# A change to a kernel

A Trainium2 kernel in Tile. Each change is traced through the code before it is run; then its result is given, and at the end why.

## The reference

~~~python
import numpy as np
import jax
import jax.numpy as jnp
def _softmax(x, axis=-1):
    return jax.nn.softmax(x, axis=axis)
def _gelu(x):
    return jax.nn.gelu(x, approximate=True)
def _silu(x):
    return jax.nn.silu(x)
def _sigmoid(x):
    return jax.nn.sigmoid(x)
def _layernorm(x, axis=-1, eps=1e-05):
    m = jnp.mean(x, axis=axis, keepdims=True)
    v = jnp.var(x, axis=axis, keepdims=True)
    return (x - m) / jnp.sqrt(v + eps)
def _scatter_add(tgt, idx, src, axis=0):
    return tgt.at[idx].add(src)
def _segment_sum(src, seg, n):
    return jax.ops.segment_sum(src, seg, n)
kernel_name = 'mk_gnn_ffn_d1_gnn_r8_8e7c6c'
def setup_inputs(seed: int=0):
    np.random.seed(seed)
    _w = jnp.asarray
    def _rec_inputs():
        import jax
        import jax.numpy as jnp
        _gk = jax.random.key(seed)
        x = -0.0002117 + 1 * jax.random.normal(jax.random.fold_in(_gk, 1), (6250, 256), jnp.float32)
        src = jax.random.randint(jax.random.fold_in(_gk, 2), (100000,), 0, 6250, jnp.int32)
        dst = jnp.minimum((6250 * jax.random.uniform(jax.random.fold_in(_gk, 3), (100000,)) ** 2.0).astype(jnp.int32), 49999)
        _o = jnp.argsort(dst, stable=True)
        src = src[_o]
        dst = dst[_o]
        edge_attr_2 = jax.random.uniform(jax.random.fold_in(_gk, 11), (100000, 2), jnp.float32, 0.0, 1)
        return (x, src, dst, edge_attr_2)
    x, src, dst, edge_attr_2 = _rec_inputs()
    def _L0_gnn_setup():
        import jax, jax.numpy as jnp
        import numpy as np
        N_NODES = 12500
        N_EDGES = 200000
        IN_FEATS = 256
        OUT_FEATS = 64
        NUM_HEADS = 4
        key = jax.random.key(seed)
        k_h, k_adj, k_dir, k_wf, k_wr, k_af = jax.random.split(key, 6)
        h = jax.random.normal(k_h, (N_NODES, IN_FEATS), dtype=jnp.float32)
        adj = jax.random.randint(k_adj, (2, N_EDGES), 0, N_NODES, dtype=jnp.int64)
        bit = jax.random.randint(k_dir, (N_EDGES,), 0, 2).astype(jnp.float32)
        direction = jnp.stack([bit, 1.0 - bit], axis=1)
        s_w = float(np.sqrt(6.0 / (IN_FEATS + OUT_FEATS)))
        s_a = float(np.sqrt(6.0 / (NUM_HEADS + OUT_FEATS)))
        W_forward = jax.random.uniform(k_wf, (OUT_FEATS, IN_FEATS), jnp.float32, -s_w, s_w)
        W_reverse = jax.random.uniform(k_wr, (OUT_FEATS, IN_FEATS), jnp.float32, -s_w, s_w)
        attn_forward = jax.random.uniform(k_af, (1, NUM_HEADS, OUT_FEATS), jnp.float32, -s_a, s_a)
        return {'h': h, 'adj': adj, 'direction': direction, 'W_forward': W_forward, 'W_reverse': W_reverse, 'attn_forward': attn_forward}
    _L0_gnn_all = _L0_gnn_setup()
    _L0_gnn_in = {k: v for k, v in _L0_gnn_all.items() if k in ('W_forward', 'W_reverse', 'attn_forward')}
    del _L0_gnn_all
    def _L0_ffn_setup():
        import math
        import jax, jax.numpy as jnp
        import numpy as np
        CAPACITY_FACTOR = 1.25
        key = jax.random.key(seed)
        ks = jax.random.split(key, 5)
        B, L, D, F, E = (8, 1024, 256, 1024, 8)
        h = jax.random.normal(ks[0], (B, L, D), dtype=jnp.float32)
        gate_w = jax.random.normal(ks[1], (D, E), dtype=jnp.float32) * 0.02
        gate_b = jnp.zeros((E,), dtype=jnp.float32)
        w1 = jax.random.normal(ks[2], (E, D, F), dtype=jnp.float32) * (1.0 / math.sqrt(D))
        b1 = jnp.zeros((E, F), dtype=jnp.float32)
        w2 = jax.random.normal(ks[3], (E, F, D), dtype=jnp.float32) * (1.0 / math.sqrt(F))
        b2 = jnp.zeros((E, D), dtype=jnp.float32)
        return {'h': h, 'gate_w': gate_w, 'gate_b': gate_b, 'w1': w1, 'b1': b1, 'w2': w2, 'b2': b2}
    _L0_ffn_all = _L0_ffn_setup()
    _L0_ffn_in = {k: v for k, v in _L0_ffn_all.items() if k in ('gate_w', 'gate_b', 'w1', 'b1', 'w2', 'b2')}
    del _L0_ffn_all
    return {'x': x, 'src': src, 'dst': dst, 'edge_attr_2': edge_attr_2, 'L0_gnn_W_forward': _L0_gnn_in['W_forward'], 'L0_gnn_W_reverse': _L0_gnn_in['W_reverse'], 'L0_gnn_attn_forward': _L0_gnn_in['attn_forward'], 'L0_ffn_gate_w': _L0_ffn_in['gate_w'], 'L0_ffn_gate_b': _L0_ffn_in['gate_b'], 'L0_ffn_w1': _L0_ffn_in['w1'], 'L0_ffn_b1': _L0_ffn_in['b1'], 'L0_ffn_w2': _L0_ffn_in['w2'], 'L0_ffn_b2': _L0_ffn_in['b2']}
def reference(x, src, dst, edge_attr_2, L0_gnn_W_forward, L0_gnn_W_reverse, L0_gnn_attn_forward, L0_ffn_gate_w, L0_ffn_gate_b, L0_ffn_w1, L0_ffn_b1, L0_ffn_w2, L0_ffn_b2):
    import jax
    import jax.numpy as jnp
    def _L0_gnn_ref(h, adj, direction, W_forward, W_reverse, attn_forward):
        import jax, jax.numpy as jnp
        import numpy as np
        N_NODES = 12500
        N_EDGES = 200000
        IN_FEATS = 256
        OUT_FEATS = 64
        NUM_HEADS = 4
        N = h.shape[0]
        H = attn_forward.shape[1]
        h_fwd = h @ W_forward.T
        h_rev = h @ W_reverse.T
        src, dst = (adj[0], adj[1])
        messages = h_fwd[src] * direction[:, 0:1] + h_rev[src] * direction[:, 1:2]
        scores = jnp.einsum('ef,hf->eh', messages, attn_forward[0])
        scores = jax.nn.leaky_relu(scores, negative_slope=0.2)
        exp_scores = jnp.exp(scores - scores.max(axis=0, keepdims=True))
        sum_exp = jax.ops.segment_sum(exp_scores, dst, num_segments=N)
        norm = exp_scores / (sum_exp[dst] + 1e-10)
        outs = [jax.ops.segment_sum(messages * norm[:, hd:hd + 1], dst, num_segments=N) for hd in range(H)]
        out = jnp.stack(outs, axis=1)
        return out.reshape(N, -1)
    def _L0_ffn_ref(h, gate_w, gate_b, w1, b1, w2, b2):
        import math
        import jax, jax.numpy as jnp
        import numpy as np
        CAPACITY_FACTOR = 1.25
        B, L, D = h.shape
        E = gate_w.shape[1]
        T = B * L
        C = max(1, math.ceil(CAPACITY_FACTOR * T / E))
        x = h.reshape(T, D)
        logits = x @ gate_w + gate_b
        probs = jax.nn.softmax(logits, axis=-1)
        idx = jnp.argmax(probs, axis=-1)
        prb = jnp.take_along_axis(probs, idx[:, None], axis=1)[:, 0]
        one_hot = jax.nn.one_hot(idx, E, dtype=jnp.float32)
        pos = (jnp.cumsum(one_hot, axis=0) * one_hot).sum(-1).astype(jnp.int32) - 1
        kept = pos < C
        pos_safe = jnp.where(kept, pos, C)
        buf = jnp.zeros((E, C, D), dtype=h.dtype).at[idx, pos_safe].set(x, mode='drop')
        hmid = jax.nn.relu(jnp.einsum('ecd,edf->ecf', buf, w1) + b1[:, None, :])
        ybuf = jnp.einsum('ecf,efd->ecd', hmid, w2) + b2[:, None, :]
        pos_g = jnp.minimum(pos, C - 1)
        y_tok = ybuf[idx, pos_g] * (prb * kept)[:, None]
        y = y_tok.reshape(B, L, D)
        y = jnp.nan_to_num(y, nan=0.0, posinf=10000.0, neginf=-10000.0)
        return y
    edge_index = jnp.stack([src, dst])
    x = x + _L0_gnn_ref(_layernorm(x, axis=-1), edge_index, edge_attr_2, L0_gnn_W_forward, L0_gnn_W_reverse, L0_gnn_attn_forward)
    x = x + _L0_ffn_ref(_layernorm(x, axis=-1)[None], L0_ffn_gate_w, L0_ffn_gate_b, L0_ffn_w1, L0_ffn_b1, L0_ffn_w2, L0_ffn_b2)[0]
    return x
~~~

## The kernel

This version passes the check below. Parts that the changes do not touch are left out, as marked.

~~~python
from contextlib import ExitStack
import concourse.bass as bass
import concourse.tile as tile
from concourse import mybir
from concourse._compat import with_exitstack
from concourse.masks import make_identity
F32 = mybir.dt.float32
I32 = mybir.dt.int32
AF = mybir.ActivationFunctionType
OP = mybir.AluOpType
AX = mybir.AxisListType
P = 128
# ... lines 13 to 31 left out
):
    nc = tc.nc
    N, D = x.shape
    NE = src.shape[0]
    _, H, O = attn.shape
    E, _, FF = w1.shape
    DC, FC = D // P, FF // P
    EPS = 1e-5
    CAP = max(1, -((-5 * N) // (4 * E)))
    CH = 7
    NT = -(-N // P)
    NCK = NT // CH
# ... lines 44 to 53 left out
    ACC = H * O + H
# ... lines 55 to 57 left out
    NSLOT = E * CAP
    const = ctx.enter_context(tc.tile_pool(name="const", bufs=1))
    wpool = ctx.enter_context(tc.tile_pool(name="wexp", bufs=2))
    dram = ctx.enter_context(tc.tile_pool(name="dram", bufs=1, space=bass.MemoryType.DRAM))
    ident = const.tile([P, P], F32, name="ident")
    make_identity(nc, ident)
    before = const.tile([P, P], F32, name="before")
# ... lines 65 to 75 left out
    zeros = const.tile([P, 1024], F32, name="zeros")
# ... lines 77 to 79 left out
    nc.gpsimd.affine_select(out=big, in_=big, compare_op=OP.is_gt, fill=-1e30, base=P - 1,
                            pattern=[[0, 1]], channel_multiplier=-1)
    node_tab = dram.tile([N, ROW], F32, name="node_tab")
    tabs = [dram.tile([TROWS, ACC], F32, name=f"tab{k}") for k in range(NTAB)]
    buf = dram.tile([NSLOT + NT * P, D], F32, name="buf")
    ybuf = dram.tile([NSLOT + 1, D], F32, name="ybuf")
# ... lines 86 to 92 left out
    def load_nodes(t, c):
        r0 = c * CH * P
# ... lines 95 to 98 left out
        r1 = (NT - 1) * P
        nc.sync.dma_start(t[:, :CH - 1, :], x[r0:r1, :].rearrange("(n p) d -> p n d", p=P))
        nc.sync.dma_start(t[:LAST, CH - 1, :], x[r1:N, :])
    def store_nodes(to, t, c):
        r0 = c * CH * P
# ... lines 104 to 106 left out
        r1 = (NT - 1) * P
# ... lines 108 to 129 left out
    with tc.tile_pool(name="p1", bufs=2) as p1, \
            tc.tile_pool(name="ps1", bufs=2, space=bass.MemoryType.PSUM) as ps1:
# ... lines 132 to 166 left out
    ep = edges.enter_context(tc.tile_pool(name="edges", bufs=1))
# ... lines 168 to 187 left out
    nc.gpsimd.iota(tri, pattern=[[0, 1]], base=TRASH, channel_multiplier=1)
# ... lines 189 to 196 left out
    with tc.tile_pool(name="p2", bufs=4) as p2:
        for g, (j0, j1) in enumerate(groups):
            n = j1 - j0
            gt = p2.tile([P, G, ROW], F32, name="gt")
            for j in range(j0, j1):
                nc.gpsimd.indirect_dma_start(
                    out=gt[:, j - j0, :], out_offset=None, in_=node_tab,
                    in_offset=bass.IndirectOffsetOnAxis(ap=srci[:, j:j + 1], axis=0))
# ... lines 205 to 218 left out
    with tc.tile_pool(name="p3", bufs=2) as p3, \
            tc.tile_pool(name="ps3", bufs=2, space=bass.MemoryType.PSUM) as ps3:
# ... lines 221 to 227 left out
        for g, (j0, j1) in enumerate(groups):
# ... lines 229 to 264 left out
            for i in range(n):
# ... lines 266 to 269 left out
                nc.gpsimd.indirect_dma_start(
                    out=tabs[(j0 + i) % NTAB],
                    out_offset=bass.IndirectOffsetOnAxis(ap=idx[:, i:i + 1], axis=0),
                    in_=r, in_offset=None, compute_op=OP.add)
    edges.close()
    late = ctx.enter_context(tc.tile_pool(name="late", bufs=1))
    x2 = [late.tile([P, CH, D], F32, name=f"x2_{c}") for c in range(NCK)]
# ... lines 277 to 284 left out
    nc.sync.dma_start(gb, bass.AP(tensor=gate_b.tensor, offset=gate_b.offset, ap=[[0, P], [1, E]]))
# ... lines 286 to 289 left out
    base = late.tile([P, E], F32, name="base")
    nc.vector.tensor_scalar(base, rank, -float(CAP), float(CAP * E), op0=OP.mult, op1=OP.add)
    ij = late.tile([P, NT], I32, name="ij")
    nc.gpsimd.iota(ij, pattern=[[P, NT]], base=NSLOT, channel_multiplier=1)
    own = late.tile([P, NT], F32, name="own")
# ... lines 295 to 298 left out
    with tc.tile_pool(name="p4", bufs=2) as p4, \
            tc.tile_pool(name="ps4", bufs=2, space=bass.MemoryType.PSUM) as ps4:
        for c in range(NCK):
            n0, n1 = c * CH, (c + 1) * CH
            r0 = n0 * P
# ... lines 304 to 318 left out
            h = p4.tile([P, CH, D], F32, name="h2", bufs=3)
# ... lines 320 to 342 left out
            prob = p4.tile([P, CH], F32, name="prob")
# ... lines 344 to 360 left out
            has = p4.tile([P, CH], F32, name="has")
# ... lines 362 to 370 left out
            for n in range(CH):
                put = nc.gpsimd.indirect_dma_start(
                    out=buf,
                    out_offset=bass.IndirectOffsetOnAxis(ap=to_put[:, n0 + n:n0 + n + 1], axis=0),
# ... lines 375 to 378 left out
    with tc.tile_pool(name="p5", bufs=2) as p5, \
            tc.tile_pool(name="ps5", bufs=2, space=bass.MemoryType.PSUM) as ps5:
# ... lines 381 to 387 left out
        nc.sync.dma_start(b2b, bass.AP(tensor=b2.tensor, offset=b2.offset, ap=[[0, P], [D, E], [1, D]]))
        half = -(-CAP // 2)
        spans = [(0, half), (half, CAP)]
        rows = [(r, min(r + P, CAP)) for r in range(0, CAP, P)]
        for e in range(E):
# ... lines 393 to 397 left out
            for q in range(0, len(rows), 2):
                pt = ps5.tile([P, DC, 2 * P], F32, name="pt5")
                for i, (a, b) in enumerate(rows[q:q + 2]):
                    xe = p5.tile([P, D], F32, name="xe", bufs=8)
# ... lines 402 to 420 left out
                py = ps5.tile([P, D], F32, name="py")
# ... lines 422 to 431 left out
    with tc.tile_pool(name="p6", bufs=2) as p6:
        for c in range(NCK):
            t = p6.tile([P, CH, D], F32, name="yt")
            for n in range(CH):
                j = c * CH + n
                yg = p6.tile([P, D], F32, name="yg", bufs=4)
                nc.gpsimd.indirect_dma_start(
                    out=yg, out_offset=None, in_=ybuf,
                    in_offset=bass.IndirectOffsetOnAxis(ap=to_get[:, j:j + 1], axis=0))
                nc.scalar.activation(t[:, n, :], yg, AF.Copy, scale=weight[:, j:j + 1])
            fin = p6.tile([P, CH, D], I32, name="fin")
# ... lines 443 to 466 left out
):
    nc = tc.nc
    N, D = x.shape
    NE = src.shape[0]
    _, H, O = attn.shape
    E, _, FF = w1.shape
    DC, FC = D // P, FF // P
    EPS = 1e-5
    CAP = max(1, -((-5 * N) // (4 * E)))
    CH = 7
    NT = -(-N // P)
    NCK = NT // CH
# ... lines 479 to 482 left out
    ACC = H * O + H
    ET = -(-NE // P)
    EFULL = NE // P
    EREST = NE - EFULL * P
    EB = -(-ET // P)
    GB = 12
    def tiles_of(n, sign):
        u = (n / N) ** 0.5
# ... lines 491 to 500 left out
    TROWS = N + P - 1
    PASS = (256, 256, 256, 256)
    NP = len(PASS)
    SM = max(PASS)
    OFF = [sum(PASS[:p]) for p in range(NP + 1)]
    TOT = OFF[NP]
    NSLOT = E * TOT
    CK = 4
    chunks = [list(range(t, min(t + CK, NT))) for t in range(1, NT, CK)] + [[0]]
# ... lines 510 to 512 left out
    flags = ctx.enter_context(tc.tile_pool(name="flags", bufs=1))
    bad_i = flags.tile([1, 1], I32, name="bad_i")
    dram = ctx.enter_context(tc.tile_pool(name="dram", bufs=1, space=bass.MemoryType.DRAM))
    node_tab = dram.tile([N, ROW], F32, name="node_tab")
# ... lines 517 to 523 stand in the diff
    wpool = fast.enter_context(tc.tile_pool(name="wexp", bufs=2))
    ident = const.tile([P, P], F32, name="ident")
    make_identity(nc, ident)
    upto = const.tile([P, P], F32, name="upto")
    nc.gpsimd.memset(upto, 1.0)
    nc.gpsimd.affine_select(out=upto, in_=upto, compare_op=OP.is_ge, fill=0.0, base=0,
                            pattern=[[1, P]], channel_multiplier=-1)
    first_row = const.tile([P, P], F32, name="first_row")
    nc.gpsimd.memset(first_row, 1.0)
    nc.gpsimd.affine_select(out=first_row, in_=first_row, compare_op=OP.is_ge, fill=0.0, base=0,
                            pattern=[[0, P]], channel_multiplier=-1)
# ... lines 535 to 538 left out
    zeros = const.tile([P, 1024], F32, name="zeros")
    nc.vector.memset(zeros, 0.0)
    no_edge = const.tile([P, 1], F32, name="no_edge")
    nc.gpsimd.memset(no_edge, 0.0)
    nc.gpsimd.affine_select(out=no_edge, in_=no_edge, compare_op=OP.is_ge, fill=-1e30,
                            base=EREST - 1, pattern=[[0, 1]], channel_multiplier=-1)
    iq = const.tile([P, P], I32, name="iq")
    nc.gpsimd.iota(iq, pattern=[[1, P]], base=0, channel_multiplier=0)
    lane = const.tile([P, P], F32, name="lane")
    nc.vector.tensor_copy(lane, iq)
    def load_nodes(t, tiles):
        n, r0 = len(tiles), tiles[0] * P
        if tiles[-1] < NT - 1:
            nc.sync.dma_start(t, x[r0:r0 + n * P, :].rearrange("(n p) d -> p n d", p=P))
            return
        nc.vector.memset(t[96:P, n - 1, :], 0.0)
        r1 = (NT - 1) * P
        nc.sync.dma_start(t[:, :n - 1, :], x[r0:r1, :].rearrange("(n p) d -> p n d", p=P))
        nc.sync.dma_start(t[:LAST, n - 1, :], x[r1:N, :])
    def store_nodes(to, t, tiles):
        n, r0 = len(tiles), tiles[0] * P
# ... lines 560 to 562 left out
        r1 = (NT - 1) * P
# ... lines 564 to 588 left out
    with tc.tile_pool(name="p1", bufs=2) as p1, \
            tc.tile_pool(name="ps1", bufs=2, space=bass.MemoryType.PSUM) as ps1:
# ... lines 591 to 607 left out
        for c in range(NCK):
            xt = p1.tile([P, CH, D], F32, name="xt", bufs=3)
            tiles = list(range(c * CH, (c + 1) * CH))
# ... lines 611 to 623 left out
    ep = edges.enter_context(tc.tile_pool(name="edges", bufs=1))
# ... lines 625 to 635 left out
    with tc.tile_pool(name="pi", bufs=1) as pi, \
            tc.tile_pool(name="psi", bufs=2, space=bass.MemoryType.PSUM) as psi:
# ... lines 638 to 668 left out
    with tc.tile_pool(name="psf", bufs=1, space=bass.MemoryType.PSUM) as psf:
# ... lines 670 to 686 left out
    for tile_, g0, g1 in lasts:
        nc.vector.tensor_tensor(carry_from[:, g0:g1], tile_, high[:, g0:g1], OP.is_equal)
    base_f = pp.tile([1, NG], F32, name="base_f")
    nc.vector.tensor_scalar(base_f, begin[0:1, :], 0.0, float(N - 1), op0=OP.max, op1=OP.min)
    nc.vector.tensor_copy(base_i, base_f)
    t0 = pp.tile([P, ET], F32, name="t0")
    nc.vector.tensor_scalar(t0[:, 0:HEAD], local[:, 0:HEAD], float(P - 1), None, op0=OP.subtract)
# ... lines 694 to 699 left out
    nc.vector.tensor_scalar(wrong[:, 2:3], wrong[:, 2:3], float(WROWS), None, op0=OP.is_gt)
# ... lines 701 to 705 left out
    nc.vector.tensor_scalar(wrong[0:1, 4:5], wrong[0:1, 4:5], 0.0, None, op0=OP.is_le)
    nc.vector.tensor_scalar(wrong[:, 5:6], starts[:, 0:1], float(P - 1), None, op0=OP.is_gt)
    ready = []
    nr = 0
    for tiles in chunks[:-1]:
        top = min((tiles[-1] + 1) * P, N)
        g = next((g for g, (i0, i1) in enumerate(groups) if i0 >= tiles_of(top, 1)), NG)
        if g < NG:
            nc.vector.tensor_scalar(t0[:, nr:nr + 1], starts[:, g:g + 1], float(top), None, op0=OP.is_lt)
            nr += 1
# ... lines 716 to 723 stand in the diff
    order = [(i, min(i + GB, TOP)) for i in range(HEAD, TOP, GB)]
    if TOP < ET:
        order.append((TOP, ET))
# ... lines 727 to 735 left out
    nc.scalar.dma_start(gb, bass.AP(tensor=gate_b.tensor, offset=gate_b.offset, ap=[[0, P], [1, E]]))
    b2b = ep.tile([P, E, D], F32, name="b2b")
    nc.scalar.dma_start(b2b, bass.AP(tensor=b2.tensor, offset=b2.offset, ap=[[0, P], [D, E], [1, D]]))
    b1t = ep.tile([P, E * FC], F32, name="b1t")
    with tc.tile_pool(name="pb1", bufs=1) as pb1, \
            tc.tile_pool(name="psb", bufs=1, space=bass.MemoryType.PSUM) as psb:
        b1n = pb1.tile([E * FC, P], F32, name="b1n")
# ... lines 743 to 746 left out
        ii = pb1.tile([P, NT], I32, name="ii")
        nc.gpsimd.iota(ii[:, :E], pattern=[[-1, E]], base=E, channel_multiplier=0)
        rank = ep.tile([P, E], F32, name="rank")
# ... lines 750 to 755 stand in the diff
        nc.vector.tensor_scalar(valid, own, float(NSLOT + N), None, op0=OP.is_lt)
    base = ep.tile([P, E], F32, name="base")
    nc.vector.tensor_scalar(base, rank, -float(TOT), float(TOT * E), op0=OP.mult, op1=OP.add)
    carry = ep.tile([P, E], F32, name="carry")
    nc.vector.memset(carry, 0.0)
# ... lines 761 to 766 stand in the diff
    place = ep.tile([P, NT], F32, name="place")
    prob = ep.tile([P, NT], F32, name="prob")
    slot = ep.tile([P, NT], F32, name="slot")
    weight = ep.tile([P, NT], F32, name="weight")
    to_get = ep.tile([P, NT], I32, name="to_get")
    to_put = ep.tile([P, NT], I32, name="to_put")
    tinies = ep.tile([P, len(chunks), H], F32, name="tinies")
# ... lines 774 to 783 stand in the diff
        def turn(b, k0, k1):
            o = P + H + b % 2 * (2 + H) * GB
            return fixed[:, o + k0 * GB:o + k1 * GB]
# ... lines 787 to 791 left out
        def term(to, nb, got):
            top = p4.tile([P, H], F32, name="top_s")
# ... lines 794 to 796 left out
            over = p4.tile([P, H], F32, name="over_s", bufs=2)
            nc.vector.tensor_reduce(over, pm, AX.X, OP.max)
            nc.vector.tensor_sub(over, over, shift)
            nc.vector.tensor_scalar(to, over, SPREAD, None, op0=OP.min)
            nc.scalar.activation(to, to, AF.Exp)
            yield 0.0
            nc.vector.tensor_scalar(to, to, 1e-10, None, op0=OP.mult)
            got.append(over)
        gts, vs = {}, {}
        pool_work = []
        def gathers(b):
            i0, i1 = order[b]
            gts[b] = p2.tile([P, GB, ROW], F32, name="gt", bufs=3)
            for i in range(i0, i1):
                nc.gpsimd.indirect_dma_start(
                    out=gts[b][:, i - i0, :], out_offset=None, in_=node_tab,
                    in_offset=bass.IndirectOffsetOnAxis(ap=srci[:, i:i + 1], axis=0))
                if (i - i0) % 2 == 1 and pool_work:
                    pool_work.pop(0)()
# ... lines 816 to 860 left out
        taken = {"released": 0, "passes": 0, "before": None, "pv": None}
        def windows(b, half):
# ... lines 863 to 874 left out
            if a0 == g0:
                taken["pv"] = ps2.tile([P, ACC], F32, name="pv", bufs=2)
            pv = taken["pv"]
            for i in range(a0, a1):
                if g and i == g1 - 1:
                    nc.tensor.matmul(pv[0:1, :], carry_from[:, g - 1:g], taken["before"], start=False, stop=False)
# ... lines 881 to 883 left out
            r = p2.tile([P, ACC], F32, name="r", bufs=3)
            nc.scalar.copy(r, pv)
            if g is None:
                nc.sync.dma_start(sums_b, r)
                return
            row = nc.values_load(base_i[0:1, g:g + 1], engines=(mybir.EngineType.SP,), min_val=0,
                                 max_val=N - 1, skip_runtime_bounds_check_because="clamped")
            nr = P if g == NG - 1 else WROWS
            nc.sync.dma_start(sums[bass.ds(row, nr), :], r[:nr, :])
            taken["before"] = vl if a1 == i1 else v[:, a1 - 1 - i0, :]
        def wide(a, k):
            return a.unsqueeze(2).to_broadcast([P, k, E])
        def every(a, k):
            return a.unsqueeze(1).to_broadcast([P, k, E])
        def route(c, p):
# ... lines 899 to 905 stand in the diff
            if n0 == 0:
                part_b = p4.tile([P, 1, ACC], F32, name="part_b")
                nc.sync.dma_start(part_b, sums_b[0:P, :].rearrange("(n p) a -> p n a", p=P))
# ... lines 909 to 913 left out
            den = p4.tile([P, CK, H], F32, name="den")[:, :k, :]
            nc.vector.tensor_scalar(den, part[:, :, H * O:ACC], 0.0, 3e38, op0=OP.is_equal, op1=OP.mult)
# ... lines 916 to 919 left out
            attn_out = part[:, :, 0:H * O].rearrange("p n (h o) -> p n h o", h=H)
            nc.vector.tensor_mul(attn_out, attn_out, den.unsqueeze(3).to_broadcast([P, k, H, O]))
            nc.vector.tensor_add(x2, x2, part[:, :, 0:H * O])
# ... lines 923 to 929 stand in the diff
                kk = min(2, k - n)
                pt = ps2.tile([P, 2, DC, P], F32, name="pt", tag="acc", bufs=3)
                for q in range(kk):
                    for d in range(DC):
                        nc.tensor.transpose(pt[:, q, d, :], h[:, n + q, d * P:(d + 1) * P], ident)
                ht = p4.tile([P, 2, DC, P], F32, name="ht", bufs=2)
                nc.scalar.copy(ht[:, :kk], pt[:, :kk])
                hts.append(ht)
            yield 0.43 * k
            pl = ps2.tile([P, CK, E], F32, name="pl", tag="acc", bufs=3)
# ... lines 940 to 944 left out
            lg = p4.tile([P, CK, E], F32, name="lg")[:, :k, :]
            nc.vector.tensor_add(lg, pl[:, :k, :], every(gb, k))
            top = p4.tile([P, CK], F32, name="top")[:, :k]
            nc.vector.tensor_reduce(top, lg, AX.X, OP.max)
            hot = hots[:, n0:n1, :]
            nc.vector.tensor_tensor(hot, lg, wide(top, k), OP.is_equal)
            nc.vector.tensor_mul(hot, hot, every(rank, k))
            first = p4.tile([P, CK], F32, name="first")[:, :k]
            nc.vector.tensor_reduce(first, hot, AX.X, OP.max)
            nc.vector.tensor_tensor(hot, hot, wide(first, k), OP.is_equal)
            if n1 == NT:
                nc.vector.tensor_mul(hot, hot, wide(valid[:, n0:n1], k))
            nc.vector.tensor_sub(lg, lg, wide(top, k))
            ex = p4.tile([P, CK, E], F32, name="ex")[:, :k, :]
            nc.scalar.activation(ex, lg, AF.Exp)
            pre = ps2.tile([P, 2, CK, E], F32, name="pre", tag="acc", bufs=3)
# ... lines 961 to 963 left out
            cum = p4.tile([P, CK, E], F32, name="cum")[:, :k, :]
            if n0 == 0:
                nc.vector.tensor_scalar(carry, carry, float(CAP), None, op0=OP.min)
                nc.vector.tensor_copy(head_n, pre[:, 1, 0, :])
# ... lines 968 to 970 left out
            nc.vector.tensor_add(cum, cum, pre[:, 0, :k])
            nc.vector.tensor_mul(cum, cum, hot)
# ... lines 973 to 978 stand in the diff
            has = p4.tile([P, CK], F32, name="has")[:, :k]
            if n0 == 0:
                nc.vector.tensor_copy(has, valid[:, n0:n1])
            else:
                nc.vector.scalar_tensor_tensor(has, place[:, n0:n1], float(CAP), valid[:, n0:n1],
                                               op0=OP.is_le, op1=OP.mult)
            tmp = p4.tile([P, CK], F32, name="tmp")[:, :k]
            nc.vector.tensor_sub(tmp, slot[:, n0:n1], own[:, n0:n1])
            nc.vector.tensor_mul(tmp, tmp, has)
            nc.vector.tensor_add(tmp, tmp, own[:, n0:n1])
            nc.vector.tensor_scalar(to_put[:, n0:n1], tmp, 0.0, float(NSLOT + NT * P - 1),
                                    op0=OP.max, op1=OP.min)
            def put(n):
# ... lines 992 to 998 stand in the diff
                    tc.declare_no_dep(ins.ins, other.ins, reason="rows of an earlier pass")
                puts.append(ins)
            todo.extend(lambda n=n: put(n) for n in range(k))
        def begin_pass(p):
            nc.vector.tensor_sub(lead, base, done)
            nc.vector.tensor_scalar(lead, lead, float(OFF[p] - 1), None, op0=OP.add)
        def end_pass(p):
            nc.vector.tensor_scalar(kept, carry, float(CAP), None, op0=OP.min)
            if p == NP - 1:
                nc.vector.tensor_copy(kept, carry)
            nc.vector.tensor_sub(late_by[:, p, :], kept, done)
            nc.vector.tensor_scalar(late_by[:, p, :], late_by[:, p, :], float(OFF[p]), float(OFF[min(p + 2, NP)]),
# ... lines 1011 to 1018 stand in the diff
                nc.sync.dma_start(w1s[i], w1[jobs[i][1]].rearrange("(c p) f -> p c f", p=P))
        def fetch_w2(i):
            if i < len(jobs):
                w2s[i] = wpool.tile([P, FC, D], F32, name="w2t")
                nc.sync.dma_start(w2s[i], w2[jobs[i][1]].rearrange("(c p) d -> p c d", p=P))
        def fetch_rows(i):
            if i < len(jobs) and i not in xs and jobs[i][0] < taken["released"]:
                p, e = jobs[i]
                S = PASS[p]
# ... lines 1028 to 1034 stand in the diff
            xT = p5.tile([P, DC, SM], F32, name="xT", bufs=1)
            for j0 in range(0, S // P, 2):
                k = min(2, S // P - j0)
                px = ps2.tile([P, DC, 2 * P], F32, name="px")[:, :, :k * P]
                for j in range(k):
                    for d in range(DC):
                        nc.tensor.transpose(px[:, d, j * P:(j + 1) * P], xe[:, j0 + j, d * P:(d + 1) * P], ident)
                nc.scalar.copy(xT[:, :, j0 * P:(j0 + k) * P], px)
                yield xT
        behind = []
        def outputs(py, i, j0, k):
            p, e = jobs[i]
            S = PASS[p]
            J = S // P
            a = e * TOT + OFF[p]
            y = p5.tile([P, 2, D], F32, name="y")[:, :k, :]
            nc.vector.tensor_add(y, py, b2b[:, e, :].unsqueeze(1).to_broadcast([P, k, D]))
# ... lines 1052 to 1060 stand in the diff
            cost = next(ffn, None)
            for job in late:
                outputs(*job)
            return cost
        def experts():
# ... lines 1066 to 1069 left out
            for i, (p, e) in enumerate(jobs):
                S = PASS[p]
                J = S // P
                FB = 512 // S
                while taken["released"] <= p:
# ... lines 1075 to 1079 left out
                w1t, w2t = w1s.pop(i), w2s.pop(i)
                hf = p5.tile([P, FC, SM], F32, name="hf", bufs=1)
                for f0 in range(0, FC, FB):
                    ph = ps2.tile([P, FB, S], F32, name="ph", tag="acc", bufs=3)
                    for f in range(f0, f0 + FB):
                        for d in range(DC):
                            nc.tensor.matmul(ph[:, f - f0, :], w1t[:, d, f * P:(f + 1) * P], xT[:, d, :S],
                                             start=(d == 0), stop=(d == DC - 1))
                    for f in range(f0, f0 + FB):
                        nc.scalar.activation(hf[:, f, :S], ph[:, f - f0, :], AF.Relu,
                                             bias=b1t[:, e * FC + f:e * FC + f + 1])
                    yield 0.85 * FB * J
# ... lines 1092 to 1095 left out
                for j0 in range(0, J, 2):
# ... lines 1097 to 1100 left out
                    py = ps2.tile([P, 2, D], F32, name="py", tag="acc", bufs=3)[:, :k, :]
# ... lines 1102 to 1107 left out
                    behind.append((py, i, j0, k))
                    yield 3.4
                fetch_w2(i + 2)
        def settle(n0, n1):
            k = n1 - n0
            has = p4.tile([P, NT], F32, name="has_l")[:, :k]
            if n0 > EARLY:
                t = p4.tile([P, NT, E], F32, name="cnt_l")[:, :k, :]
                nc.vector.tensor_mul(t, hots[:, n0:n1, :], every(head_n, k))
                nc.vector.tensor_reduce(has, t, AX.X, OP.add)
                nc.vector.tensor_add(has, has, place[:, n0:n1])
                nc.vector.scalar_tensor_tensor(has, has, float(CAP), valid[:, n0:n1], op0=OP.is_le, op1=OP.mult)
            else:
                nc.vector.tensor_copy(has, valid[:, n0:n1])
            nc.vector.tensor_mul(weight[:, n0:n1], prob[:, n0:n1], has)
            nc.vector.scalar_tensor_tensor(has, slot[:, n0:n1], -float(NSLOT), has, op0=OP.add, op1=OP.mult)
            nc.vector.tensor_scalar(has, has, 0.0, -float(NSLOT), op0=OP.min, op1=OP.max)
            nc.vector.tensor_scalar(to_get[:, n0:n1], has, float(NSLOT), None, op0=OP.add)
        fetched = []
        def fetch_outputs(tiles):
            k, n0 = len(tiles), tiles[0]
            yg = p6.tile([P, 2, D], F32, name="yg", bufs=3)[:, :k, :]
            for n in range(k):
                nc.gpsimd.indirect_dma_start(
                    out=yg[:, n, :], out_offset=None, in_=ybuf,
                    in_offset=bass.IndirectOffsetOnAxis(ap=to_get[:, n0 + n:n0 + n + 1], axis=0))
            xr = p6.tile([P, 2, D], F32, name="xr")[:, :k, :]
            nc.sync.dma_start(xr, x2_d[n0 * P:(n0 + k) * P, :].rearrange("(n p) d -> p n d", p=P))
            fetched.append((tiles, yg, xr))
        def finish():
            tiles, yg, xr = fetched.pop(0)
# ... lines 1139 to 1149 stand in the diff
        routing, todo = [], []
        ffn = experts()
        held = []
# ... lines 1153 to 1156 left out
        def routes_of(c):
# ... lines 1158 to 1160 left out
            if chunks[c][-1] == LASTS[next_p]:
                end_pass(next_p)
                wait_pass.append(next_p)
                next_p += 1
                if next_p < NP:
                    begin_pass(next_p)
                yield 0.0
        def step_routing(k):
            nonlocal credit
            for _ in range(k):
                while routing:
                    cost = next(routing[0], None)
                    if cost is None:
                        routing.pop(0)
# ... lines 1175 to 1177 left out
        def step_experts(share):
            nonlocal credit
            credit = min(credit + share, share)
            while credit > 0 and b > 12:
                cost = step_ffn()
                if cost is None:
# ... lines 1184 to 1187 left out
        started = {}
        for b in range(NB + 1):
            for p in [p for p, at in started.items() if b >= at]:
# ... lines 1191 to 1198 stand in the diff
            if b:
                windows(b - 1, 0)
            step_experts(SHARE / 2)
# ... lines 1202 to 1207 left out
            while next_c < len(chunks) and done_at[next_c] < b:
                routing.append(routes_of(next_c))
# ... lines 1210 to 1214 left out
            if b + 3 < NB:
                gathers(b + 3)
            if not pool_work and not held and not todo:
# ... lines 1218 to 1223 stand in the diff
                step_ffn()
        for put in pool_work + held + todo:
            put()
        taken["released"] = NP
        last = [0] + [t for t in LASTS[:-1]] + [NT - 1]
        fetch = []
        for q in range(NP):
            tiles = list(range(last[q] + 1, last[q + 1] + 1))
            fetch.append([tiles[i:i + 2] for i in range(0, len(tiles), 2)])
        fetch[-1].append([0])
# ... lines 1234 to 1258 stand in the diff
            pass
        over = got[0]
        near = p4.tile([P, len(chunks), H], F32, name="near")
        nc.vector.tensor_sub(near, tiny.unsqueeze(1).to_broadcast([P, len(chunks), H]), tinies)
        nc.vector.scalar_tensor_tensor(near, least, 2.0 ** -20, near, op0=OP.mult, op1=OP.subtract)
        bad = p4.tile([P, 5], F32, name="bad")
        nc.vector.tensor_reduce(bad[:, 0:1], near.rearrange("p c h -> p (c h)"), AX.X, OP.min)
        nc.vector.tensor_scalar(bad[:, 0:1], bad[:, 0:1], 0.0, 0.0, op0=OP.is_ge, op1=OP.is_equal)
        nc.vector.tensor_reduce(bad[:, 1:2], over, AX.X, OP.max)
        nc.vector.tensor_scalar(bad[:, 1:2], bad[:, 1:2], SPREAD, 0.0, op0=OP.is_le, op1=OP.is_equal)
        nc.vector.tensor_reduce(bad[:, 2:3], wrong, AX.X, OP.max)
        nc.vector.tensor_reduce(bad[:, 3:4], late_by[:, 0:NP, :].rearrange("p k e -> p (k e)"), AX.X, OP.max)
        nc.vector.tensor_reduce(bad[:, 4:5], bad[:, 0:4], AX.X, OP.max)
# ... lines 1272 to 1277 stand in the diff
                           skip_runtime_bounds_check_because="a count over 128 partitions")
    with tc.If(bad_v > 0):
        general_path(tc, x, src, dst, edge_attr, w_fwd, w_rev, attn, gate_w, gate_b, w1, b1, w2, b2, out)
# ... lines 1281 to 1283 left out
def kernel(**inputs):
# ... lines 1285 to 1291 left out
    for name in _INS:
        a = _np.ascontiguousarray(inputs[name])
        arrays[f"in_{name}_dram"] = a
        args.append(nc.dram_tensor(f"in_{name}_dram", a.shape, _mybir.dt.from_np(a.dtype), kind="ExternalInput").ap())
    for i, (shape, dtype) in enumerate(_OUTS):
        dt = _mybir.dt.from_np(_np.dtype(dtype))
        args.append(nc.dram_tensor(f"out_{i}_dram", shape, dt, kind="ExternalOutput").ap())
# ... lines 1299 to 1303 left out
~~~

## The check

Each version is built for the chip and then run in the instruction-level simulator with its race detector on. The run must end, and the outputs must be finite and agree with the reference within bounds. A version can fail by a data race, a semaphore race, a deadlock, NaN or inf, wrong values, a read of memory that it has not written, or a refusal by the build. The simulator fills memory that was never written with NaN and refuses most reads of bytes that still belong to an earlier tile. Tile gives a tile its slot at its first write; tiles of one tag take their slots in the order in which the code first writes them, while other ready work may be reordered; a deadlock over slots is found when the kernel is built.

## Change 1, to the kernel above

~~~diff
--- before.py
+++ after.py
@@ -517,7 +517,8 @@
     sums = dram.tile([TROWS, ACC], F32, name="sums")
     sums_b = dram.tile([P, ACC], F32, name="sums_b")
     x2_d = dram.tile([NT * P, D], F32, name="x2_d")
-    buf = dram.tile([NSLOT + NT * P, D], F32, name="buf")
+    BW = 2 * D + 2
+    buf = dram.tile([NSLOT + NT * P, BW], F32, name="buf")
     ybuf = dram.tile([NSLOT + 1, D], F32, name="ybuf")
     fast = ctx.enter_context(ExitStack())
     const = fast.enter_context(tc.tile_pool(name="const", bufs=1))
@@ -716,8 +717,17 @@
         ready.append(g)
     nc.vector.tensor_reduce(wrong[:, 6:7], t0[:, 0:nr], AX.X, OP.max)
     prep.close()
-    def clear(t, r):
-        nc.sync.dma_start(t[r:r + 512, :].rearrange("(p n) d -> p (n d)", n=4), zeros)
+    def clear(r):
+        nc.sync.dma_start(buf[r:r + 512, 0:D].rearrange("(p n) d -> p n d", n=4),
+                          zeros.rearrange("p (n d) -> p n d", n=4))
+    def clear_last(e):
+        r0, r1 = e * TOT + OFF[NP - 2], (e + 1) * TOT
+        J = (r1 - r0) // P
+        nc.sync.dma_start(ybuf[r0:r1, :].rearrange("(p n) d -> p (n d)", n=J), zeros[:, 0:J * D])
+        r0 = e * TOT + OFF[NP - 1]
+        J = (r1 - r0) // P
+        nc.sync.dma_start(buf[r0:r1, 2 * D:BW].rearrange("(p n) k -> p n k", n=J),
+                          zeros[:, 0:2 * J].rearrange("p (n k) -> p n k", k=2))
     nc.sync.dma_start(sums[N:TROWS, :], zeros[0:TROWS - N, 0:ACC])
     nc.sync.dma_start(sums[0:P, :], zeros[:, 0:ACC])
     nc.sync.dma_start(ybuf[NSLOT:NSLOT + 1, :], zeros[0:1, :D])
@@ -750,6 +760,10 @@
         nc.vector.tensor_copy(rank, ii[:, :E])
         ij = pb1.tile([P, NT], I32, name="ij")
         nc.gpsimd.iota(ij, pattern=[[P, NT]], base=NSLOT, channel_multiplier=1)
+        il = pb1.tile([P, PASS[NP - 1] // P], I32, name="il")
+        nc.gpsimd.iota(il, pattern=[[1, PASS[NP - 1] // P]], base=1, channel_multiplier=PASS[NP - 1] // P)
+        nth = ep.tile([P, PASS[NP - 1] // P], F32, name="nth")
+        nc.vector.tensor_copy(nth, il)
         own = ep.tile([P, NT], F32, name="own")
         nc.vector.tensor_copy(own, ij)
         valid = ep.tile([P, NT], F32, name="valid")
@@ -761,6 +775,7 @@
     kept = ep.tile([P, E], F32, name="kept")
     done = ep.tile([P, E], F32, name="done")
     nc.vector.memset(done, 0.0)
+    room = ep.tile([P, E], F32, name="room")
     lead = ep.tile([P, E], F32, name="lead")
     head_n = ep.tile([P, E], F32, name="head_n")
     hots = ep.tile([P, NT, E], F32, name="hots")
@@ -774,10 +789,11 @@
     least = ep.tile([P, len(chunks), H], F32, name="least")
     late_by = ep.tile([P, 2 * NP + 1, E], F32, name="late_by")
     puts, x_loads = [], []
-    with tc.tile_pool(name="p2", bufs=2) as p2, tc.tile_pool(name="p4", bufs=1) as p4, \
-            tc.tile_pool(name="p5", bufs=2) as p5, tc.tile_pool(name="p6", bufs=2) as p6, \
+    with tc.tile_pool(name="p4", bufs=1) as p4, tc.tile_pool(name="p5", bufs=2) as p5, \
             tc.tile_pool(name="ps2", bufs=1, space=bass.MemoryType.PSUM) as ps2, \
-            tc.manual_schedule():
+            tc.manual_schedule(), ExitStack() as last_pools:
+        edge_pools = ExitStack()
+        p2 = edge_pools.enter_context(tc.tile_pool(name="p2", bufs=2))
         fixed = ps2.tile([P, P + H + 2 * (2 + H) * GB], F32, name="fixed")
         nc.vector.tensor_copy(fixed[:, 0:P], lane)
         lane_p, shift_p = fixed[:, 0:P], fixed[:, P:P + H]
@@ -899,7 +915,9 @@
             tiles = chunks[c]
             k, n0 = len(tiles), tiles[0]
             n1, r0 = n0 + k, n0 * P
-            x2 = p4.tile([P, CK, D], F32, name="x2")[:, :k, :]
+            hx = p4.tile([P, CK, BW], F32, name="hx", bufs=2)[:, :k, :]
+            h, x2 = hx[:, :, 0:D], hx[:, :, D:2 * D]
+            nc.vector.tensor_scalar(hx[:, :, 2 * D], own[:, n0:n1], float(1 - NSLOT), None, op0=OP.add)
             load_nodes(x2, tiles)
             part = p4.tile([P, CK, ACC], F32, name="part")[:, :k, :]
             nc.sync.dma_start(part, sums[r0:r0 + k * P, :].rearrange("(n p) a -> p n a", p=P))
@@ -923,7 +941,6 @@
             nc.sync.dma_start(x2_d[r0:r0 + k * P, :].rearrange("(n p) d -> p n d", p=P), x2)
             mv, sd = moments(p4, x2, k)
             yield 0.0
-            h = p4.tile([P, CK, D], F32, name="h2", bufs=2)[:, :k, :]
             normalized(p4, h, x2, mv, sd, k)
             hts = []
             for n in range(0, k, 2):
@@ -973,6 +990,7 @@
             nc.vector.tensor_reduce(place[:, n0:n1], cum, AX.X, OP.add)
             nc.vector.tensor_reduce(prob[:, n0:n1], ex, AX.X, OP.add)
             nc.vector.reciprocal(prob[:, n0:n1], prob[:, n0:n1])
+            nc.vector.tensor_copy(hx[:, :, 2 * D + 1], prob[:, n0:n1])
             nc.vector.tensor_mul(ex, hot, every(lead, k))
             nc.vector.tensor_reduce(slot[:, n0:n1], ex, AX.X, OP.add)
             nc.vector.tensor_add(slot[:, n0:n1], slot[:, n0:n1], place[:, n0:n1])
@@ -992,7 +1010,7 @@
                 ins = nc.gpsimd.indirect_dma_start(
                     out=buf,
                     out_offset=bass.IndirectOffsetOnAxis(ap=to_put[:, n0 + n:n0 + n + 1], axis=0),
-                    in_=h[:, n, :], in_offset=None)
+                    in_=hx[:, n, :], in_offset=None)
                 for other in puts:
                     tc.declare_no_dep(ins.ins, other.ins, reason="each token has a row of its own")
                 for other in x_loads:
@@ -1011,8 +1029,10 @@
                                     op0=OP.add, op1=OP.is_gt)
             nc.vector.tensor_scalar(done, done, float(PASS[p]), None, op0=OP.add)
             nc.vector.tensor_tensor(done, done, kept, OP.min)
+            if p == NP - 2:
+                nc.vector.tensor_scalar(room, done, -1.0, float(CAP), op0=OP.mult, op1=OP.add)
         jobs = [(p, e) for p in range(NP) for e in range(E)]
-        w1s, w2s, xs = {}, {}, {}
+        w1s, w2s, xs, xm = {}, {}, {}, {}
         def fetch_w1(i):
             if i < len(jobs):
                 w1s[i] = wpool.tile([P, DC, FF], F32, name="w1t")
@@ -1028,7 +1048,10 @@
                 J = S // P
                 a = e * TOT + OFF[p]
                 xs[i] = p5.tile([P, SM // P, D], F32, name="xe", bufs=3)[:, :J, :]
-                x_loads.append(nc.sync.dma_start(xs[i], buf[a:a + S, :].rearrange("(p j) d -> p j d", j=J)))
+                x_loads.append(nc.sync.dma_start(xs[i], buf[a:a + S, 0:D].rearrange("(p j) d -> p j d", j=J)))
+                if p == NP - 1:
+                    xm[i] = p6.tile([P, J, D + 2], F32, name="xm", bufs=E)
+                    x_loads.append(nc.sync.dma_start(xm[i], buf[a:a + S, D:BW].rearrange("(p j) d -> p j d", j=J)))
         def columns(i):
             S = PASS[jobs[i][0]]
             xe = xs.pop(i)
@@ -1052,9 +1075,35 @@
             up = p5.tile([P, 2, D], F32, name="up", bufs=1)[:, :k, :]
             nc.vector.tensor_scalar(up, y, 0.0, None, op0=OP.max)
             nc.vector.scalar_tensor_tensor(y, y, 0.0, up, op0=OP.min, op1=OP.add)
-            nc.sync.dma_start(ybuf[a:a + S, :].rearrange("(p j) d -> p j d", j=J)[:, j0:j0 + k, :], y)
+            if p < NP - 1:
+                nc.sync.dma_start(ybuf[a:a + S, :].rearrange("(p j) d -> p j d", j=J)[:, j0:j0 + k, :], y)
+            else:
+                scatters.append((last_outputs(y, xm[i], e), xm[i]))
             if e == E - 1 and j0 + k == J:
                 taken["passes"] = p + 1
+        scatters = []
+        def last_outputs(y, xe, e):
+            J = PASS[NP - 1] // P
+            number, pr = xe[:, :, D], xe[:, :, D + 1]
+            w = p6.tile([P, J], F32, name="w_l")
+            nc.vector.tensor_scalar(w, nth, room[:, e:e + 1], None, op0=OP.is_le)
+            nc.vector.scalar_tensor_tensor(w, number, float(P), w, op0=OP.is_le, op1=OP.max)
+            nc.vector.tensor_mul(w, w, pr)
+            to = p6.tile([P, J], F32, name="to_f")
+            nc.vector.tensor_scalar(to, number, 0.0, float(2 * N), op0=OP.is_equal, op1=OP.mult)
+            row = p6.tile([P, J], I32, name="row_l", bufs=E)
+            nc.vector.scalar_tensor_tensor(row, number, -1.0, to, op0=OP.add, op1=OP.add)
+            for j in range(J):
+                nc.scalar.activation(y[:, j, :], y[:, j, :], AF.Copy, scale=w[:, j:j + 1])
+            nc.vector.tensor_add(xe[:, :, 0:D], xe[:, :, 0:D], bounded(y, J))
+            return row
+        def bounded(y, k):
+            fin = p6.tile([P, 2, D], I32, name="fin")[:, :k, :]
+            nc.vector.tensor_scalar(fin, y, 0.0, 0.0, op0=OP.mult, op1=OP.is_equal)
+            o = p6.tile([P, 2, D], F32, name="o")[:, :k, :]
+            nc.vector.tensor_scalar(o, y, 1e4, -1e4, op0=OP.min, op1=OP.max)
+            nc.vector.copy_predicated(o, fin, y)
+            return o
         def step_ffn():
             late = behind[:]
             del behind[:]
@@ -1139,11 +1188,7 @@
             k, n0 = len(tiles), tiles[0]
             for n in range(k):
                 nc.scalar.activation(yg[:, n, :], yg[:, n, :], AF.Copy, scale=weight[:, n0 + n:n0 + n + 1])
-            fin = p6.tile([P, 2, D], I32, name="fin", bufs=1)[:, :k, :]
-            nc.vector.tensor_scalar(fin, yg, 0.0, 0.0, op0=OP.mult, op1=OP.is_equal)
-            o = p6.tile([P, 2, D], F32, name="o", bufs=1)[:, :k, :]
-            nc.vector.tensor_scalar(o, yg, 1e4, -1e4, op0=OP.min, op1=OP.max)
-            nc.vector.copy_predicated(o, fin, yg)
+            o = bounded(yg, k)
             nc.vector.tensor_add(o, o, xr)
             store_nodes(out, o, tiles)
         SHARE = 10.0
@@ -1191,8 +1236,9 @@
                 taken["released"] = p + 1
                 del started[p]
             if b < NSLOT // 512:
-                clear(buf, 512 * b)
-                clear(ybuf, 512 * b)
+                clear(512 * b)
+            if b < E:
+                clear_last(b)
             if b < NB:
                 messages(b)
             step_routing(1)
@@ -1218,6 +1264,8 @@
                 for p in wait_pass:
                     started[p] = b + 3
                 del wait_pass[:]
+        edge_pools.close()
+        p6 = last_pools.enter_context(tc.tile_pool(name="p6", bufs=2))
         while routing:
             step_routing(1)
             for _ in range(2):
@@ -1234,25 +1282,7 @@
         settle(1, EARLY + 1)
         settle(EARLY + 1, NT)
         settle(0, 1)
-        work, pieces, counted = [], 0, 0
-        while step_ffn() is not None or behind:
-            while counted < taken["passes"] - 1:
-                work += fetch[counted]
-                counted += 1
-            pieces += 1
-            if pieces % 3 == 0:
-                if len(fetched) > 1 or fetched and not work:
-                    finish()
-                if work:
-                    fetch_outputs(work.pop(0))
-        for q in range(counted, NP - 1):
-            work += fetch[q]
-        for tiles in work + fetch[NP - 1]:
-            if len(fetched) > 1:
-                finish()
-            fetch_outputs(tiles)
-        while fetched:
-            finish()
+        nc.vector.tensor_sub(room, room, head_n)
         tiny = p4.tile([P, H], F32, name="tiny_all")
         got = []
         for _ in term(tiny, NB, got):
@@ -1272,6 +1302,39 @@
         pb_ = ps2.tile([P, 1], F32, name="pb_", tag="acc", bufs=3)
         nc.tensor.matmul(pb_, ones, bad[:, 4:5], start=True, stop=True)
         nc.vector.tensor_copy(bad_i, pb_[0:1, :])
+        def write_last():
+            rows, xe = scatters.pop(0)
+            for j in range(PASS[NP - 1] // P):
+                ins = nc.gpsimd.indirect_dma_start(
+                    out=out, out_offset=bass.IndirectOffsetOnAxis(ap=rows[:, j:j + 1], axis=0),
+                    in_=xe[:, j, 0:D], in_offset=None, bounds_check=N - 1, oob_is_err=False)
+                for other in written:
+                    tc.declare_no_dep(ins.ins, other.ins, reason="each token has a row of its own")
+                written.append(ins)
+        work, written, pieces, counted = [], [], 0, 0
+        while step_ffn() is not None or behind:
+            while counted < min(taken["passes"] - 1, NP - 2):
+                work += fetch[counted]
+                counted += 1
+            if taken["passes"] == NP - 1 and counted == NP - 2:
+                work += fetch[NP - 2] + fetch[NP - 1]
+                counted = NP
+            pieces += 1
+            if pieces % 2 == 0:
+                if len(fetched) > 1 or fetched and not work:
+                    finish()
+                if work:
+                    fetch_outputs(work.pop(0))
+            if counted == NP and not work and not fetched:
+                while scatters:
+                    write_last()
+        while work or fetched:
+            if len(fetched) > 1 or not work:
+                finish()
+            if work:
+                fetch_outputs(work.pop(0))
+        while scatters:
+            write_last()
     edges.close()
     fast.close()
     bad_v = nc.values_load(bad_i[0:1, 0:1], min_val=0, max_val=P,
~~~

### Trace

1. The hunks in order.
- `buf` widens from D=256 to `BW` = 514 columns.
- `clear` now zeroes columns 0:256 of `buf`. `clear_last(e)` zeroes some `ybuf` rows and columns 512:514 of some `buf` rows.
- `il` and `nth` [P,2] are new, and so is `room` [P,E].
- Pool p6 opens after p2 closes.
- `route` builds `hx` [P,4,514], bufs=2, holding h, x2, a token number and a probability. The tile "h2" goes.
- `put` scatters the whole of `hx[:, n, :]`.
- `end_pass` sets `room` at pass 2.
- `fetch_rows` adds `xm` [P,2,258], bufs=E, for the last pass.
- `outputs` stores to `ybuf` only for passes 0 to 2. Pass 3 goes through `last_outputs`.
- `bounded` replaces the inline clamp in `finish`.
- `clear` and `clear_last` run in the edge loop.
- The closing loop moves below the checks, with `write_last` scattering to `out`.

2. Constants: N=6250 and E=8. `CAP` is -((-31250)//32) = 977. `PASS` sums to TOT=1024, OFF=[0,256,512,768,1024], NSLOT=8192 and NT=49. `NSLOT // 512` is 16.

3. Does `clear` cover the h columns? Trips b=0, 1, ..., 15 zero rows 0..511, 512..1023, ..., 7680..8191 in columns 0:256. Each view is [128,4,256] and `zeros` is viewed as [128,4,256], so the shapes match. The matmul input `xs` reads only `0:D`, so every byte it reads has been written. That closes for the expert products.

4. Does `clear_last` cover the rest? For e=0, r0=512, r1=1024 and J=4, so the `ybuf` rows of passes 2 and 3 take `zeros[:, 0:1024]`. Then r0=768 and J=2, so `buf[768:1024, 512:514]` takes `zeros[:, 0:4]` viewed as [128,2,2]. For e=7 the ranges are 7680..8191 and 7936..8191. Columns 256:512 of `buf` appear in neither function.

5. `ybuf` before its first gather: gathers start when `taken["passes"] - 1` is at least 1, so passes 0 and 1 have been stored. Passes 2 and 3 are zeroed and row NSLOT is zeroed separately. Every row that `in_=ybuf` spans has then been written. This closes.

6. Who writes `buf` columns 256:512? Only `put`, with `in_=hx[:, n, :]`, and only at rows holding a token. A token past CAP gets `has` = 0 and goes to its own row at or above NSLOT. Tile 0 is the exception, since its `has` is `valid`. The carry before tile 0 is clamped to CAP, so tile 0 may exceed CAP by its own count for that expert.

7. Can those writes fill the last-pass rows? The last pass holds 8*256 = 2048 rows. There are 6250 tokens, averaging 781 per expert, against 768 slots in the first three passes. Filling all 1024 slots of every expert would need 8192 rows, and only 6250 tokens exist. At least 1942 expert rows therefore hold no token. Such rows in an earlier pass are never read beyond column D.
For a last-pass row to be full in every expert, each expert must reach slot 1023. A pass that ends short (`done` taken as the minimum with `kept`) leaves holes earlier, but the last pass still needs 256 late tokens for each expert. `late_by` sends the kernel to `general_path` only on counts that are too large. With `LASTS` in omitted lines, the exact occupancy cannot be formed. By place, though, non-head tokens stop at 977, so slots 978..1023 of an expert (46 rows or more) can be reached only by tile-0 tokens. Tile 0 has 128 tokens for 8*46 = 368 such rows. Some of them are certainly unwritten if `done` reaches 768. If `done` is smaller, the last pass starts at a smaller place, so filling it needs 256 further tokens in each of eight experts. With about 781 per expert and passes 0 to 2 meant to carry most of them, that is out of reach on ordinary counts.

8. Does anything read those bytes? `xm[i]` loads `buf[a:a + S, D:BW]`, which is columns 256:514 of all 256 rows. For an empty row, columns 512:514 are zero and columns 256:512 were never written. The simulator holds NaN there, so the DMA reads NaN.

9. Does the NaN stay harmless? `nc.vector.tensor_add(xe[:, :, 0:D], xe[:, :, 0:D], bounded(y, J))` covers all partitions and both j. The bounded y is finite, but NaN plus a finite value is NaN.
The row number for an empty slot is -1 + 2N = 12499, above `bounds_check=N - 1`, so the scatter drops it and the NaN does not reach `out`. The output would be right, but the NaN exists on the way, and the read is of memory never written.

10. The number and weight: `own` is NSLOT + token, so `number` is token+1, exact in fp32, and number ≤ 128 marks tile 0. `nth` is 1+2p+j, matching the "(p j)" row order. `room` is CAP - done - head_n, so nth ≤ room is place + head_n ≤ CAP, the rule in `settle`. The probability column is written by `tensor_copy(hx[:, :, 2 * D + 1], ...)` before `put`. Values close.

11. Is `room` final before it is used? `head_n` is subtracted after the routing loop and before the closing `step_ffn` loop. The steps inside the routing loop are few and the jobs run pass by pass, so reaching pass-3 outputs there is unlikely. The lines that bound it are left out.

12. `p6` is a closure name bound after the edge loop. `fetch_rows` touches it only for p=3, which needs `released` = 4. Pass 3 ends with the chunk at `LASTS[3]`, whose timing is in omitted lines, and the later `taken["released"] = NP` supplies the release. No fault is shown.

13. Slots: `xm` and `row_l` have bufs=8 for eight last-pass jobs, so no reuse is needed before `write_last`. `hx` costs 2*8224 = 16448 bytes, where x2 and h2 cost 4096+8192 = 12288, and p6 now takes space p2 has released. No slot cycle appears.

14. Order on `out`: scatters waive dependencies only against `written`, which holds scatters alone. Their dependency on the stores of `store_nodes` stays, so the scatter lands after the plain store of the same row. Valid rows are unique, as the DMA rules in the Trainium skill require of one indirect DMA. Dropped rows repeat 12499 but write nothing.

15. The one fault the printed lines show is the unwritten `buf[:, 256:512]` in empty last-pass rows, loaded into `xm` and added on VectorE. It does not depend on the schedule. Because it surfaces as NaN fill rather than as another tile's bytes, the forecast is NaN on the way, with a never-written read as the other name for it. What could save the version is a check that looks only at the final outputs, since those rows are dropped.

Verdict before the run: it produces NaN or inf (chance of passing: 30 in 100).

### Result

The version produced NaN or inf.

~~~text
NonfiniteError: buf_65 has 25600 nan elements, 38.759689922480625%
~~~

## Trying a fix

Steps 6 to 9 hold. `buf_65` has 25600 / 0.38759689922 = 66048 elements, the [128, 2, 258] of one `xm`; its 25600 NaNs are 100 empty rows times 256 columns. `clear_last` starts at `2 * D`; it must start at `D`.

~~~diff
--- before.py
+++ after.py
@@ -727,6 +727,6 @@
         r0 = e * TOT + OFF[NP - 1]
         J = (r1 - r0) // P
-        nc.sync.dma_start(buf[r0:r1, 2 * D:BW].rearrange("(p n) k -> p n k", n=J),
-                          zeros[:, 0:2 * J].rearrange("p (n k) -> p n k", k=2))
+        nc.sync.dma_start(buf[r0:r1, D:BW].rearrange("(p n) k -> p n k", n=J),
+                          zeros[:, 0:(BW - D) * J].rearrange("p (n k) -> p n k", k=BW - D))
     nc.sync.dma_start(sums[N:TROWS, :], zeros[0:TROWS - N, 0:ACC])
     nc.sync.dma_start(sums[0:P, :], zeros[:, 0:ACC])
~~~

All 256 last-pass rows of each expert now get zeros in columns 256 to 513, exactly what `xm` reads, so empty rows hold finite values. The source takes 516 of the 1024 columns of `zeros`, and no tile grows. The clears keep their trips, no later than the existing `clear` calls. The remaining risk is a fault that the NaN hid: the bounded scatter to `out`, its waived dependencies, or the timing of `room` and `p6` in left-out lines. Chance of passing: 85 in 100.

The patched version passed the check.

The run confirms that the patched version passes, in the simulator only, as it was not run on a chip. By the code no output row changes, so the patch only quiets the check; it gives up nothing of the change but clears more bytes. "Steps 6 to 9 hold" passes over step 7's 46, which should be 47. "it must start at `D`" is too strong: widening `clear` to `2 * D` would cover those columns too, with a source to match, since four rows of 512 columns need 2048 and `zeros` has 1024.

## Why change 1 failed

The rule, from the statement of the check, is that never-written memory holds NaN. Before the change, `clear` zeroed whole rows of `buf`, all that the loads read.

On a chip the stale bytes would be added only within their own row. That row's index, 2N - 1 = 12499, is beyond `bounds_check=N - 1` with `oob_is_err=False`. By the code only the checker objects (not run on a chip).

The trace in hindsight. The trace's forecast was right. Step 8 decided it, with step 6. The 100 empty rows in one load settle, for that load, the occupancy that step 7 could only estimate.

Step 7 miscounts with "slots 978..1023 of an expert (46 rows or more)". With `done` at 768 the slot is place - 1, so place 977 ends at index 976. Indices 977 to 1023 are 47 rows, or 376 over eight experts, not "8*46 = 368". The conclusion stands.

Steps 7, 11 and 12 rested partly on left-out lines; the patched version's pass showed no fault there. Step 15's doubt, a check that looks only at final outputs, is settled: an intermediate buffer was named.

To carry over. When a DRAM row is widened and a later load takes the added columns of every row, including slots no scatter fills, check that the clearing writes cover every loaded column, even where the results of empty slots are dropped afterwards.
